# Splitting the first block's layer-norm application between GpSimd and ScalarE, and reordering the first two units' matmuls

A Trainium2 kernel in raw Bass, reviewed for correctness before it was run.

## The reference

~~~python
import numpy as np
import jax
import jax.numpy as jnp
def _softmax(x, axis=-1):
    return jax.nn.softmax(x, axis=axis)
def _gelu(x):
    return jax.nn.gelu(x, approximate=True)
def _silu(x):
    return jax.nn.silu(x)
def _sigmoid(x):
    return jax.nn.sigmoid(x)
def _layernorm(x, axis=-1, eps=1e-05):
    m = jnp.mean(x, axis=axis, keepdims=True)
    v = jnp.var(x, axis=axis, keepdims=True)
    return (x - m) / jnp.sqrt(v + eps)
def _scatter_add(tgt, idx, src, axis=0):
    return tgt.at[idx].add(src)
def _segment_sum(src, seg, n):
    return jax.ops.segment_sum(src, seg, n)
kernel_name = 'mk_adj_preln_d1_adj_r2_e95156'
def setup_inputs(seed: int=0):
    np.random.seed(seed)
    _w = jnp.asarray
    def _rec_inputs():
        import jax
        import jax.numpy as jnp
        _gk = jax.random.key(seed)
        x = -0.0005207 + 1.001 * jax.random.normal(jax.random.fold_in(_gk, 1), (4096, 128), jnp.float32)
        _w = (1.0 + jnp.arange(4096, dtype=jnp.float32)) ** (-0.5)
        _w = _w / _w.mean()
        _pij = jnp.clip(0.000488281 * _w[:, None] * _w[None, :], 0.0, 1.0)
        _a = jax.random.uniform(jax.random.fold_in(_gk, 2), (4096, 4096)) < _pij
        _a = jnp.logical_or(_a, jnp.eye(4096, dtype=bool))
        _af = _a.astype(jnp.float32)
        _af = _af * jax.random.uniform(jax.random.fold_in(_gk, 3), (4096, 4096), jnp.float32, 0.05, 1)
        adj = _af
        return (x, adj)
    x, adj = _rec_inputs()
    def _L0_gnn_setup():
        import jax, jax.numpy as jnp
        import numpy as np
        N = 4096
        D = 128
        L = 3
        def _cxin_conv(x, a, eps, W, b):
            ax = a @ x
            h = ax + (1.0 + eps[0]) * ax
            for i in range(L):
                h = jax.nn.relu(h @ W[i].T + b[i])
            return h
        key = jax.random.key(seed)
        ks = jax.random.split(key, 8)
        s = 1.0 / np.sqrt(D)
        return {'x1': jax.random.normal(ks[0], (N, D), jnp.float32), 'x2': jax.random.normal(ks[1], (N, D), jnp.float32), 'G1': jax.random.uniform(ks[2], (N, N), jnp.float32), 'G2': jax.random.uniform(ks[3], (N, N), jnp.float32), 'eps1': jnp.zeros((1,), jnp.float32), 'eps2': jnp.zeros((1,), jnp.float32), 'W1': jax.random.normal(ks[4], (L, D, D), jnp.float32) * s, 'b1': jnp.zeros((L, D), jnp.float32), 'W2': jax.random.normal(ks[5], (L, D, D), jnp.float32) * s, 'b2': jnp.zeros((L, D), jnp.float32), 'Wm': jax.random.normal(ks[6], (D, 2 * D), jnp.float32) * (1.0 / np.sqrt(2 * D)), 'bm': jnp.zeros((D,), jnp.float32)}
    _L0_gnn_all = _L0_gnn_setup()
    _L0_gnn_in = {k: v for k, v in _L0_gnn_all.items() if k in ('x2', 'eps1', 'eps2', 'W1', 'b1', 'W2', 'b2', 'Wm', 'bm')}
    del _L0_gnn_all
    return {'x': x, 'adj': adj, 'L0_gnn_x2': _L0_gnn_in['x2'], 'L0_gnn_eps1': _L0_gnn_in['eps1'], 'L0_gnn_eps2': _L0_gnn_in['eps2'], 'L0_gnn_W1': _L0_gnn_in['W1'], 'L0_gnn_b1': _L0_gnn_in['b1'], 'L0_gnn_W2': _L0_gnn_in['W2'], 'L0_gnn_b2': _L0_gnn_in['b2'], 'L0_gnn_Wm': _L0_gnn_in['Wm'], 'L0_gnn_bm': _L0_gnn_in['bm']}
def reference(x, adj, L0_gnn_x2, L0_gnn_eps1, L0_gnn_eps2, L0_gnn_W1, L0_gnn_b1, L0_gnn_W2, L0_gnn_b2, L0_gnn_Wm, L0_gnn_bm):
    import jax
    import jax.numpy as jnp
    def _L0_gnn_ref(x1, x2, G1, G2, eps1, eps2, W1, b1, W2, b2, Wm, bm):
        import jax, jax.numpy as jnp
        import numpy as np
        N = 4096
        D = 128
        L = 3
        def _cxin_conv(x, a, eps, W, b):
            ax = a @ x
            h = ax + (1.0 + eps[0]) * ax
            for i in range(L):
                h = jax.nn.relu(h @ W[i].T + b[i])
            return h
        out1 = _cxin_conv(x1, G1, eps1, W1, b1)
        out2 = _cxin_conv(x2, G2, eps2, W2, b2)
        merged = jnp.concatenate((out1, out2), axis=1)
        return merged @ Wm.T + bm
    h = jnp.maximum(_layernorm(x, axis=-1), 0.0)
    x = x + _L0_gnn_ref(h, L0_gnn_x2, adj, adj, L0_gnn_eps1, L0_gnn_eps2, L0_gnn_W1, L0_gnn_b1, L0_gnn_W2, L0_gnn_b2, L0_gnn_Wm, L0_gnn_bm)
    return x
_drawn_inputs = setup_inputs
def setup_inputs(seed=0):
    import zlib
    import numpy as np
    out = dict(_drawn_inputs(seed))
    spreads = {'L0_gnn_b1': (0.0, 0.1), 'L0_gnn_b2': (0.0, 0.1), 'L0_gnn_bm': (0.0, 0.1)}
    factors = {}
    for name, (base, spread) in spreads.items():
        noise = np.random.default_rng([zlib.crc32(name.encode()), seed]).standard_normal(out[name].shape)
        drawn = base * np.exp(spread * noise) if base else spread * noise
        out[name] = jnp.asarray(drawn.astype(out[name].dtype))
    for name, factor in factors.items():
        out[name] = (out[name] * factor).astype(out[name].dtype)
    return out
~~~

## The kernel before

This version passed the check below.

~~~python
from contextlib import ExitStack
import concourse.bass as bass
from concourse import mybir
def gnn_layer_kernel(nc, adj_tiles, adj_first, adj_second, x_tiles, x2_tiles, x_t, w_t, bias_t, eps, out_t):
    F32 = mybir.dt.float32
    F32R = mybir.dt.float32r
    ALU = mybir.AluOpType
    ACT = mybir.ActivationFunctionType
    UNITS_ALL, P, UNIT_COLS = adj_tiles.shape
    D = x_t.shape[0]
    N = x_t.shape[1]
    CW = 512
    JB = UNIT_COLS // CW
    CHUNKS = N // CW
    U = UNITS_ALL // CHUNKS
    BLOCKS = N // P
    RING = 4
    LAYERS = 3
    STEPS = LAYERS + 1
    MATS = 2 * LAYERS + 2
    LN_EPS = 1e-5
    BRANCH_ORDER = (1, 0)
    FIRST_BRANCH = BRANCH_ORDER[0]
    assert U % RING == 0 and U == 8
    PIECES = ((1, 1, 1, 1), (2, 2))
    X_SLOTS = 4
    WARM_UP = 15
    OPENING = [(u, c) for u in range(U - 2) for c in range(2)]
    OPENING += [(u, c) for c in range(2) for u in (U - 2, U - 1)]
    USED_AFTER = [OPENING.index((U - 1, c)) + 1 for c in range(2)]
    TURN = 2
    LAYER_AFTER = {1: 0, 3: 1, 5: 2}
    MERGE_AFTER = 6
    OPERAND_AFTER = {1: 0, 3: 1, 5: 2, 7: 3}
    TURN_LAYER_AFTER = {0: (0, 2), 2: (1, 0), 3: (1, 1), 4: (1, 2)}
    TURN_MERGE_AFTER = {1: 0, 5: 1}
    TURN_OPERAND_AFTER = {3: (0, 2), 4: (0, 3), 5: (1, 0), 6: (1, 1), 7: (1, 2)}
    LAST = CHUNKS - 1
    LAST_LAYER_AFTER = {0: 0, 1: 1, 2: 2}
    LAST_MERGE_AFTER = 3
    LAST_OPERAND_AFTER = {1: 0, 3: 1, 4: 2, 5: 3}
    SPLIT_FROM = 4
    ACT_QUARTERS, DVE_QUARTERS = (0, 2), (1, 3)
    QUARTERS = 4
    QUARTER = CW // QUARTERS
    with ExitStack() as ctx:
        def sb(name, shape, dt=F32):
            return ctx.enter_context(nc.sbuf_tensor(name, shape, dt))
        def bank(name):
            return ctx.enter_context(nc.psum_tensor(name, [P, CW], F32))
        def sem(name):
            return ctx.enter_context(nc.semaphore(name))
        adj_raw = sb("adj_raw", [P, RING, UNIT_COLS])
        adj_hi = sb("adj_hi", [P, RING, UNIT_COLS], F32R)
        adj_lo = sb("adj_lo", [P, RING, UNIT_COLS], F32R)
        feat_hi = sb("feat_hi", [P, 2, BLOCKS, D], F32R)
        feat_lo = sb("feat_lo", [P, 2, BLOCKS, D], F32R)
        x_rows = sb("x_rows", [P, X_SLOTS, JB, D])
        x2_rows = sb("x2_rows", [P, X_SLOTS, JB, D])
        stats = sb("stats", [P, JB, 6])
        mean_var = sb("mean_var", [P, JB, 2])
        var_eps = sb("var_eps", [P, JB])
        std = sb("std", [P, JB])
        rstd0 = sb("rstd0", [P, JB])
        newton = sb("newton", [P, JB])
        rstd = sb("rstd", [P, JB])
        shift = sb("shift", [P, JB])
        w_raw = sb("w_raw", [P, MATS, D])
        w_hi = sb("w_hi", [P, MATS, D], F32R)
        w_lo = sb("w_lo", [P, MATS, D], F32R)
        bias = sb("bias", [P, MATS - 1])
        eps_sb = sb("eps_sb", [P, 2])
        ax_scale = sb("ax_scale", [P, 2])
        root_of_zero = sb("root_of_zero", [P, 1])
        zeros = sb("zeros", [P, CW], mybir.dt.bfloat16)
        act_f = sb("act_f", [P, 2, CW])
        act_hi = sb("act_hi", [P, 2, CW], F32R)
        act_lo = sb("act_lo", [P, 2, CW], F32R)
        x_res = sb("x_res", [P, CW])
        y_sb = sb("y_sb", [P, CW])
        acc = [bank(f"acc{b}") for b in range(2)]
        hidden = [bank(f"hidden{b}") for b in range(2)]
        merged = bank("merged")
        second_acc = [bank(f"second_acc{b}") for b in range(2)]
        hidden_quarter = [hidden[0], second_acc[0], hidden[1], second_acc[1]]
        merged_pair = [merged, bank("merged_pair")]
        raw_loaded = [sem(f"raw_loaded{s}") for s in range(RING)]
        fine_loaded = [sem(f"fine_loaded{i}") for i in range(sum(len(p) - 1 for p in PIECES))]
        x_loaded = [sem(f"x_loaded{s}") for s in range(X_SLOTS)]
        x2_loaded = [sem(f"x2_loaded{s}") for s in range(X_SLOTS)]
        w_loaded = sem("w_loaded")
        bias_loaded = sem("bias_loaded")
        eps_loaded = sem("eps_loaded")
        res_loaded = sem("res_loaded")
        out_stored = sem("out_stored")
        hi_made = sem("hi_made")
        lo_made = sem("lo_made")
        fine_hi_made = sem("fine_hi_made")
        fine_lo_made = sem("fine_lo_made")
        zeros_made = sem("zeros_made")
        unit_used = sem("unit_used")
        stats_step = sem("stats_step")
        var_made = sem("var_made")
        std_made = sem("std_made")
        rstd_made = sem("rstd_made")
        feat1_hi_made = sem("feat1_hi_made")
        relu_made = sem("relu_made")
        feat2_hi_made = sem("feat2_hi_made")
        feat1_lo_made = sem("feat1_lo_made")
        feat2_lo_made = sem("feat2_lo_made")
        w_hi_made = sem("w_hi_made")
        w_lo_made = sem("w_lo_made")
        scale_made = sem("scale_made")
        first_acc_done = sem("first_acc_done")
        hidden_done = [sem(f"hidden_done{b}") for b in range(2)]
        act_hi_made = [sem(f"act_hi_made{b}") for b in range(2)]
        act_f_made = [sem(f"act_f_made{b}") for b in range(2)]
        act_lo_made = [sem(f"act_lo_made{b}") for b in range(2)]
        merged_done = sem("merged_done")
        y_made = sem("y_made")
        quarter_f_made = [sem(f"quarter_f_made{q}") for q in range(QUARTERS)]
        quarter_done = [sem(f"quarter_done{q}") for q in range(QUARTERS)]
        pair_y_made = [sem(f"pair_y_made{p}") for p in range(2)]
        pair_stored = [sem(f"pair_stored{p}") for p in range(2)]
        def f32(ap):
            return ap.bitcast(F32)
        def piece(s, i):
            at = sum(PIECES[s][:i])
            return range(at, at + PIECES[s][i]), (None if i == len(PIECES[s]) - 1
                                                  else sum(len(p) - 1 for p in PIECES[:s]) + i)
        def quarter(q):
            return slice(q * QUARTER, (q + 1) * QUARTER)
        def pair(p):
            return slice(2 * p * QUARTER, 2 * (p + 1) * QUARTER)
        first, late = BRANCH_ORDER
        block = ctx.enter_context(nc.Block())
        @block.sync
        def _(sp):
            def load_unit(c, u):
                sp.wait_ge(lo_made, c * U + (u + 1 - RING))
                sp.dma_start(adj_raw[:, u % RING, :], adj_tiles[c * U + u]).then_inc(raw_loaded[u % RING], 16)
            def load_x(u):
                if u >= X_SLOTS:
                    sp.wait_ge(feat1_lo_made, u + 1 - X_SLOTS)
                sp.dma_start(x_rows[:, u % X_SLOTS], x_tiles[u]).then_inc(x_loaded[u % X_SLOTS], 16)
            def load_x2(u):
                if u >= X_SLOTS:
                    sp.wait_ge(feat2_lo_made, u + 1 - X_SLOTS)
                sp.dma_start(x2_rows[:, u % X_SLOTS], x2_tiles[u]).then_inc(x2_loaded[u % X_SLOTS], 16)
            for s, (u, c) in enumerate(OPENING):
                if s == len(PIECES):
                    sp.wait_ge(fine_loaded[1], 16)
                if c == 0:
                    load_x2(u)
                    load_x(u)
                if s < len(PIECES):
                    source = (adj_first, adj_second)[s]
                    for i in range(len(PIECES[s])):
                        js, n = piece(s, i)
                        cols = slice(js.start * CW, js.stop * CW)
                        done = raw_loaded[s] if n is None else fine_loaded[n]
                        sp.dma_start(adj_raw[:, s, cols], source[i]).then_inc(done, 16)
                else:
                    if s >= RING:
                        sp.wait_ge(lo_made, s + 1 - RING)
                    sp.dma_start(adj_raw[:, s % RING, :], adj_tiles[c * U + u]).then_inc(raw_loaded[s % RING], 16)
                if s == len(OPENING) - 4:
                    sp.dma_start(w_raw[:, :, :], w_t).then_inc(w_loaded, 16)
                    sp.dma_start(bias[:, :], bias_t).then_inc(bias_loaded, 16)
                    sp.dma_start(eps_sb[:, :], eps.partition_broadcast(P)).then_inc(eps_loaded, 16)
            with sp.Fori(TURN, CHUNKS) as c:
                for u in range(U):
                    load_unit(c, u)
            sp.wait_ge(pair_y_made[0], 1)
            sp.dma_start(out_t[:, N - CW:N - 2 * QUARTER], y_sb[:, pair(0)]).then_inc(pair_stored[0], 16)
            sp.wait_ge(pair_stored[0], 16)
            sp.wait_ge(pair_stored[1], 16)
        @block.gpsimd
        def _(pool):
            for u in range(U):
                rows = slice(u * JB, (u + 1) * JB)
                pool.wait_ge(x2_loaded[u % X_SLOTS], 16 * (u // X_SLOTS + 1))
                pool.wait_ge(feat2_hi_made, u + 1)
                nc.gpsimd.tensor_tensor(feat_lo[:, 1, rows, :], x2_rows[:, u % X_SLOTS], f32(feat_hi[:, 1, rows, :]),
                                        ALU.subtract).then_inc(feat2_lo_made, 1)
                pool.wait_ge(feat1_hi_made, u + 1)
                pool.wait_ge(relu_made, u + 1)
                nc.gpsimd.tensor_tensor(feat_lo[:, 0, rows, :], x_rows[:, u % X_SLOTS], f32(feat_hi[:, 0, rows, :]),
                                        ALU.subtract).then_inc(feat1_lo_made, 1)
            pool.dma_start(x_res[:, :], x_t[:, 0:CW]).then_inc(res_loaded, 16)
            with pool.Fori(0, CHUNKS - 1) as c:
                pool.wait_ge(y_made, c + 1)
                pool.dma_start(out_t[:, bass.ds(c * CW, CW)], y_sb[:, :]).then_inc(out_stored, 16)
                pool.wait_ge(out_stored, 16 * (c + 1))
                pool.dma_start(x_res[:, :], x_t[:, bass.ds(c * CW + CW, CW)]).then_inc(res_loaded, 16)
            pool.wait_ge(out_stored, 16 * (CHUNKS - 1))
        @block.scalar
        def _(act):
            def high_of_unit(c, u):
                act.wait_ge(raw_loaded[u % RING], 16 * (c * (U // RING) + (u // RING + 1)))
                act.wait_ge(unit_used, c * U + (u + 1 - RING))
                nc.scalar.activation(adj_hi[:, u % RING, :], adj_raw[:, u % RING, :], ACT.Copy).then_inc(hi_made, 1)
            def source(m, k, b):
                if k > 0:
                    act.wait_ge(hidden_done[b], m * LAYERS + k)
                    return hidden[b], dict(func=ACT.Relu, bias=bias[:, b * LAYERS + k - 1:b * LAYERS + k])
                if b == FIRST_BRANCH:
                    act.wait_ge(first_acc_done, m + 1)
                else:
                    act.wait_ge(unit_used, USED_AFTER[m] if isinstance(m, int) and m < TURN else m * U + U)
                if isinstance(m, int) and m == 1:
                    act.wait_ge(merged_done, 1)
                return (second_acc if isinstance(m, int) and m == 1 else acc)[b], dict(func=ACT.Identity, scale=ax_scale[:, b:b + 1])
            def branch_operand(m, k, b):
                src, how = source(m, k, b)
                nc.scalar.activation(act_hi[:, b, :], src[:, :], **how).then_inc(act_hi_made[b], 1)
                nc.scalar.activation(act_f[:, b, :], src[:, :], **how).then_inc(act_f_made[b], 1)
            def operand(m, k):
                for b in BRANCH_ORDER:
                    branch_operand(m, k, b)
            def piece_high(s, i):
                js, n = piece(s, i)
                cols = slice(js.start * CW, js.stop * CW)
                act.wait_ge(raw_loaded[s] if n is None else fine_loaded[n], 16)
                nc.scalar.activation(adj_hi[:, s, cols], adj_raw[:, s, cols], ACT.Copy).then_inc(
                    hi_made if n is None else fine_hi_made, 1)
            def high_of_opening(s):
                if s < len(PIECES):
                    for i in range(len(PIECES[s])):
                        piece_high(s, i)
                    return
                act.wait_ge(raw_loaded[s % RING], 16 * (s // RING + 1))
                if s >= RING:
                    act.wait_ge(unit_used, s + 1 - RING)
                nc.scalar.activation(adj_hi[:, s % RING, :], adj_raw[:, s % RING, :], ACT.Copy).then_inc(hi_made, 1)
            def high_of_x2(u):
                act.wait_ge(x2_loaded[u % X_SLOTS], 16 * (u // X_SLOTS + 1))
                nc.scalar.activation(feat_hi[:, 1, u * JB:(u + 1) * JB, :], x2_rows[:, u % X_SLOTS],
                                     ACT.Copy).then_inc(feat2_hi_made, 1)
            def std_of_x(u):
                act.wait_ge(var_made, u + 1)
                nc.scalar.activation(std[:, :], var_eps[:, :], ACT.Sqrt).then_inc(std_made, 1)
            def rectify(u):
                act.wait_ge(rstd_made, u + 1)
                for j in range(JB):
                    xs = x_rows[:, u % X_SLOTS, j, :]
                    last = nc.scalar.activation(xs, xs, ACT.Relu, bias=shift[:, j:j + 1], scale=rstd[:, j:j + 1])
                last.then_inc(relu_made, 1)
                act.wait_ge(relu_made, u + 1)
                nc.scalar.activation(feat_hi[:, 0, u * JB:(u + 1) * JB, :], x_rows[:, u % X_SLOTS],
                                     ACT.Copy).then_inc(feat1_hi_made, 1)
            act.wait_ge(zeros_made, 1)
            nc.scalar.activation(root_of_zero[:, :], zeros[:, 0:1], ACT.Sqrt)
            for u in range(U - 2):
                high_of_x2(u)
                std_of_x(u)
                high_of_opening(2 * u)
                high_of_opening(2 * u + 1)
                rectify(u)
            for u in (U - 2, U - 1):
                high_of_x2(u)
                std_of_x(u)
                high_of_opening(OPENING.index((u, 0)))
                rectify(u)
            for u in (U - 2, U - 1):
                high_of_opening(OPENING.index((u, 1)))
            act.wait_ge(w_loaded, 16)
            nc.scalar.activation(w_hi[:, :, :], w_raw[:, :, :], ACT.Copy).then_inc(w_hi_made, 1)
            act.wait_ge(bias_loaded, 16)
            act.wait_ge(scale_made, 1)
            branch_operand(0, 0, first)
            high_of_unit(TURN, 0)
            branch_operand(0, 0, late)
            high_of_unit(TURN, 1)
            operand(0, 1)
            for u in range(2, U):
                high_of_unit(TURN, u)
                if u in TURN_OPERAND_AFTER:
                    operand(*TURN_OPERAND_AFTER[u])
            operand(1, STEPS - 1)
            with act.Fori(TURN + 1, LAST) as c:
                for u in range(U):
                    high_of_unit(c, u)
                    if u in OPERAND_AFTER:
                        operand(c - 1, OPERAND_AFTER[u])
            for u in range(U):
                high_of_unit(LAST, u)
                if u in LAST_OPERAND_AFTER:
                    operand(LAST - 1, LAST_OPERAND_AFTER[u])
            for k in range(STEPS):
                branch_operand(LAST, k, first)
            act.wait_ge(unit_used, CHUNKS * U)
            for q in range(QUARTERS):
                nc.scalar.activation(act_f[:, late, quarter(q)], acc[late][:, quarter(q)], ACT.Identity,
                                     scale=ax_scale[:, late:late + 1]).then_inc(quarter_f_made[q], 1)
            for l in range(LAYERS):
                for q in ACT_QUARTERS:
                    act.wait_ge(quarter_done[q], l + 1)
                    nc.scalar.activation(act_f[:, late, quarter(q)], hidden_quarter[q][:, 0:QUARTER], ACT.Relu,
                                         bias=bias[:, late * LAYERS + l:late * LAYERS + l + 1]).then_inc(
                                             quarter_f_made[q], 1)
            act.wait_ge(pair_y_made[1], 1)
            act.dma_start(out_t[:, N - 2 * QUARTER:N], y_sb[:, pair(1)]).then_inc(pair_stored[1], 16)
            act.wait_ge(pair_stored[1], 16)
        @block.vector
        def _(dve):
            chain = [0]
            def step(ins):
                chain[0] += 1
                ins.then_inc(stats_step, 1)
                dve.wait_ge(stats_step, chain[0])
            def low_of_unit(c, u):
                dve.wait_ge(raw_loaded[u % RING], 16 * (c * (U // RING) + (u // RING + 1)))
                dve.wait_ge(hi_made, c * U + (u + 1))
                dve.wait_ge(unit_used, c * U + (u + 1 - RING))
                nc.vector.tensor_tensor(adj_lo[:, u % RING, :], adj_raw[:, u % RING, :], f32(adj_hi[:, u % RING, :]),
                                        ALU.subtract).then_inc(lo_made, 1)
            def low_of_branch(m, k, b):
                dve.wait_ge(act_hi_made[b], m * STEPS + (k + 1))
                dve.wait_ge(act_f_made[b], m * STEPS + (k + 1))
                nc.vector.tensor_tensor(act_lo[:, b, :], act_f[:, b, :], f32(act_hi[:, b, :]),
                                        ALU.subtract).then_inc(act_lo_made[b], 1)
            def low_of_operand(m, k):
                for b in BRANCH_ORDER:
                    low_of_branch(m, k, b)
            def result(m):
                dve.wait_ge(merged_done, m + 1)
                dve.wait_ge(res_loaded, 16 * (m + 1))
                nc.vector.scalar_tensor_tensor(y_sb[:, :], merged[:, :], bias[:, MATS - 2:MATS - 1], x_res[:, :],
                                               ALU.add, ALU.add).then_inc(y_made, 1)
            def variances(u):
                dve.wait_ge(x_loaded[u % X_SLOTS], 16 * (u // X_SLOTS + 1))
                for j in range(JB):
                    last = nc.vector.bn_stats(stats[:, j, :], x_rows[:, u % X_SLOTS, j, :])
                step(last)
                for j in range(JB):
                    last = nc.vector.bn_aggr(mean_var[:, j, :], stats[:, j, :])
                step(last)
                nc.vector.tensor_scalar(var_eps[:, :], mean_var[:, :, 1], LN_EPS, None, ALU.add).then_inc(var_made, 1)
            def scale_and_shift(u):
                r0, nt = rstd0[:, :], newton[:, :]
                dve.wait_ge(std_made, u + 1)
                step(nc.vector.reciprocal(r0, std[:, :]))
                step(nc.vector.tensor_tensor(nt, r0, r0, ALU.mult))
                step(nc.vector.scalar_tensor_tensor(nt, nt, -0.5, var_eps[:, :], ALU.mult, ALU.mult))
                step(nc.vector.scalar_tensor_tensor(rstd[:, :], nt, 1.5, r0, ALU.add, ALU.mult))
                nc.vector.scalar_tensor_tensor(shift[:, :], mean_var[:, :, 0], -1.0, rstd[:, :],
                                               ALU.mult, ALU.mult).then_inc(rstd_made, 1)
            def piece_low(s, i):
                js, n = piece(s, i)
                cols = slice(js.start * CW, js.stop * CW)
                if n is None:
                    dve.wait_ge(raw_loaded[s], 16)
                    dve.wait_ge(hi_made, s + 1)
                else:
                    dve.wait_ge(fine_loaded[n], 16)
                    dve.wait_ge(fine_hi_made, n + 1)
                nc.vector.tensor_tensor(adj_lo[:, s, cols], adj_raw[:, s, cols], f32(adj_hi[:, s, cols]),
                                        ALU.subtract).then_inc(lo_made if n is None else fine_lo_made, 1)
            def low_of_opening(s):
                if s < len(PIECES):
                    for i in range(len(PIECES[s])):
                        piece_low(s, i)
                    return
                dve.wait_ge(raw_loaded[s % RING], 16 * (s // RING + 1))
                dve.wait_ge(hi_made, s + 1)
                if s >= RING:
                    dve.wait_ge(unit_used, s + 1 - RING)
                nc.vector.tensor_tensor(adj_lo[:, s % RING, :], adj_raw[:, s % RING, :], f32(adj_hi[:, s % RING, :]),
                                        ALU.subtract).then_inc(lo_made, 1)
            nc.vector.memset(zeros[:, :], 0.0).then_inc(zeros_made, 1)
            for u in range(U - 2):
                variances(u)
                scale_and_shift(u)
                low_of_opening(2 * u)
                low_of_opening(2 * u + 1)
            for u in (U - 2, U - 1):
                variances(u)
                scale_and_shift(u)
                low_of_opening(OPENING.index((u, 0)))
            for u in (U - 2, U - 1):
                low_of_opening(OPENING.index((u, 1)))
            dve.wait_ge(w_hi_made, 1)
            nc.vector.tensor_tensor(w_lo[:, :, :], w_raw[:, :, :], f32(w_hi[:, :, :]),
                                    ALU.subtract).then_inc(w_lo_made, 1)
            dve.wait_ge(eps_loaded, 16)
            dve.wait_ge(bias_loaded, 16)
            nc.vector.tensor_scalar(ax_scale[:, :], eps_sb[:, :], 1.0, 1.0, ALU.add, ALU.add).then_inc(scale_made, 1)
            low_of_branch(0, 0, first)
            low_of_unit(TURN, 0)
            low_of_branch(0, 0, late)
            low_of_unit(TURN, 1)
            low_of_operand(0, 1)
            for u in range(2, U):
                low_of_unit(TURN, u)
                if u in TURN_OPERAND_AFTER:
                    if TURN_OPERAND_AFTER[u] == (1, 0):
                        result(0)
                    low_of_operand(*TURN_OPERAND_AFTER[u])
            low_of_operand(1, STEPS - 1)
            result(1)
            with dve.Fori(TURN + 1, LAST) as c:
                for u in range(U):
                    low_of_unit(c, u)
                    if u in OPERAND_AFTER:
                        low_of_operand(c - 1, OPERAND_AFTER[u])
                result(c - 1)
            for u in range(U):
                low_of_unit(LAST, u)
                if u in LAST_OPERAND_AFTER:
                    low_of_operand(LAST - 1, LAST_OPERAND_AFTER[u])
            result(LAST - 1)
            for k in range(STEPS):
                low_of_branch(LAST, k, first)
            for l in range(LAYERS):
                for q in DVE_QUARTERS:
                    dve.wait_ge(quarter_done[q], l + 1)
                    nc.vector.tensor_scalar(act_f[:, late, quarter(q)], hidden_quarter[q][:, 0:QUARTER],
                                            bias[:, late * LAYERS + l:late * LAYERS + l + 1], 0.0,
                                            ALU.add, ALU.max).then_inc(quarter_f_made[q], 1)
            dve.wait_ge(res_loaded, 16 * CHUNKS)
            for p in range(2):
                for q in (2 * p, 2 * p + 1):
                    dve.wait_ge(quarter_done[q], LAYERS + 1)
                nc.vector.scalar_tensor_tensor(y_sb[:, pair(p)], merged_pair[p][:, 0:2 * QUARTER],
                                               bias[:, MATS - 2:MATS - 1], x_res[:, pair(p)],
                                               ALU.add, ALU.add).then_inc(pair_y_made[p], 1)
        @block.tensor
        def _(pe):
            def product(out, lhs_hi, lhs_lo, rhs_hi, rhs_lo, start, stop, lo_ready):
                nc.tensor.matmul(out, lhs_lo, rhs_hi, start=start, stop=False)
                nc.tensor.matmul(out, lhs_hi, rhs_hi, start=False, stop=False)
                if lo_ready is not None:
                    pe.wait_ge(*lo_ready)
                return nc.tensor.matmul(out, lhs_hi, rhs_lo, start=False, stop=stop)
            def columns(u, j):
                return u % RING, slice(j * CW, (j + 1) * CW)
            def opening_bank(c, b):
                return (second_acc if c else acc)[b]
            def pieces_aggregate(s, b):
                u, c = OPENING[s]
                out = opening_bank(c, b)
                parts = range(len(PIECES[s]))
                def add(feat, adj, i):
                    for j in piece(s, i)[0]:
                        slot, cols = columns(s, j)
                        last = nc.tensor.matmul(out[:, :], feat[:, b, u * JB + j, :], adj[:, slot, cols],
                                                start=(u == 0 and j == 0 and feat is feat_hi and adj is adj_hi), stop=False)
                    return last
                def low_ready(i):
                    n = piece(s, i)[1]
                    if n is None:
                        pe.wait_ge(lo_made, s + 1)
                    else:
                        pe.wait_ge(fine_lo_made, n + 1)
                pe.wait_ge(feat2_hi_made if b else feat1_hi_made, u + 1)
                if b == first:
                    for i in parts:
                        n = piece(s, i)[1]
                        if n is None:
                            pe.wait_ge(hi_made, s + 1)
                        else:
                            pe.wait_ge(fine_hi_made, n + 1)
                        add(feat_hi, adj_hi, i)
                        if i == 0:
                            pe.wait_ge(feat2_lo_made, u + 1)
                        add(feat_lo, adj_hi, i)
                        if i > 0:
                            low_ready(i - 1)
                            add(feat_hi, adj_lo, i - 1)
                    low_ready(parts[-1])
                    add(feat_hi, adj_lo, parts[-1])
                else:
                    for i in parts:
                        add(feat_hi, adj_hi, i)
                    for i in parts:
                        add(feat_hi, adj_lo, i)
                    pe.wait_ge(feat1_lo_made, u + 1)
                    for i in parts:
                        last = add(feat_lo, adj_hi, i)
                    signal(u, b, last)
            def opening_aggregate(s, b):
                u, c = OPENING[s]
                out = opening_bank(c, b)
                pe.wait_ge(hi_made, s + 1)
                pe.wait_ge(feat2_hi_made if b else feat1_hi_made, u + 1)
                pe.wait_ge(feat2_lo_made if b else feat1_lo_made, u + 1)
                for j in range(JB):
                    slot, cols = columns(s, j)
                    last = product(out[:, :], feat_hi[:, b, u * JB + j, :], feat_lo[:, b, u * JB + j, :],
                                   adj_hi[:, slot, cols], adj_lo[:, slot, cols],
                                   start=False, stop=(u == U - 1 and j == JB - 1),
                                   lo_ready=(lo_made, s + 1) if j == 0 else None)
                signal(u, b, last)
            def aggregate(c, u, b):
                if u == 0:
                    pe.wait_ge(act_f_made[b], 1 if isinstance(c, int) and c == TURN else (c - 1) * STEPS + 1)
                pe.wait_ge(hi_made, c * U + (u + 1))
                for j in range(JB):
                    s, cols = columns(u, j)
                    last = product(acc[b][:, :], feat_hi[:, b, u * JB + j, :], feat_lo[:, b, u * JB + j, :],
                                   adj_hi[:, s, cols], adj_lo[:, s, cols],
                                   start=(u == 0 and j == 0), stop=(u == U - 1 and j == JB - 1),
                                   lo_ready=(lo_made, c * U + (u + 1)) if j == 0 else None)
                signal(u, b, last)
            def signal(u, b, last):
                if b != FIRST_BRANCH:
                    last.then_inc(unit_used, 1)
                elif u == U - 1:
                    last.then_inc(first_acc_done, 1)
            def branch_layer(m, l, b):
                w = b * LAYERS + l
                pe.wait_ge(act_hi_made[b], m * STEPS + (l + 1))
                pe.wait_ge(act_f_made[b], m * STEPS + (l + 1))
                product(hidden[b][:, :], w_hi[:, w, :], w_lo[:, w, :], act_hi[:, b, :], act_lo[:, b, :],
                        start=True, stop=True,
                        lo_ready=(act_lo_made[b], m * STEPS + (l + 1))).then_inc(hidden_done[b], 1)
            def layer(m, l):
                if isinstance(m, int) and m == 0 and l == 0:
                    pe.wait_ge(w_hi_made, 1)
                    pe.wait_ge(w_lo_made, 1)
                for b in BRANCH_ORDER:
                    branch_layer(m, l, b)
            def merge(m):
                for b in BRANCH_ORDER:
                    w = 2 * LAYERS + b
                    pe.wait_ge(act_hi_made[b], m * STEPS + STEPS)
                    last = product(merged[:, :], w_hi[:, w, :], w_lo[:, w, :], act_hi[:, b, :], act_lo[:, b, :],
                                   start=(b == BRANCH_ORDER[0]), stop=(b == BRANCH_ORDER[1]), lo_ready=(act_lo_made[b], m * STEPS + STEPS))
                last.then_inc(merged_done, 1)
            def last_merge_of_first():
                w, ready = 2 * LAYERS + first, LAST * STEPS + STEPS
                pe.wait_ge(act_hi_made[first], ready)
                for p in range(2):
                    product(merged_pair[p][:, 0:2 * QUARTER], w_hi[:, w, :], w_lo[:, w, :], act_hi[:, first, pair(p)],
                            act_lo[:, first, pair(p)], start=True, stop=False,
                            lo_ready=(act_lo_made[first], ready) if p == 0 else None)
            def quarter_layer(l, q):
                pe.wait_ge(quarter_f_made[q], l + 1)
                nc.tensor.matmul(hidden_quarter[q][:, 0:QUARTER], w_raw[:, late * LAYERS + l, :],
                                 act_f[:, late, quarter(q)], start=True, stop=True).then_inc(quarter_done[q], 1)
            def quarter_merge(q):
                pe.wait_ge(quarter_f_made[q], LAYERS + 1)
                at = (q % 2) * QUARTER
                nc.tensor.matmul(merged_pair[q // 2][:, at:at + QUARTER], w_raw[:, 2 * LAYERS + late, :],
                                 act_f[:, late, quarter(q)], start=False, stop=(q % 2 == 1)).then_inc(quarter_done[q], 1)
            pe.wait_ge(zeros_made, 1)
            for _ in range(WARM_UP):
                nc.tensor.matmul(merged[:, :], zeros[:, 0:P], zeros[:, :], start=True, stop=True)
            for s in range(0, len(OPENING), 2):
                for b in BRANCH_ORDER:
                    for at in (s, s + 1):
                        if at < len(PIECES):
                            pieces_aggregate(at, b)
                        else:
                            opening_aggregate(at, b)
                    if s == len(OPENING) - 2:
                        layer(0, 0 if b == first else 1)
            for u in range(U):
                for b in BRANCH_ORDER:
                    aggregate(TURN, u, b)
                if u in TURN_LAYER_AFTER:
                    layer(*TURN_LAYER_AFTER[u])
                if u in TURN_MERGE_AFTER:
                    merge(TURN_MERGE_AFTER[u])
            with pe.Fori(TURN + 1, LAST) as c:
                for u in range(U):
                    for b in BRANCH_ORDER:
                        aggregate(c, u, b)
                    if u in LAYER_AFTER:
                        layer(c - 1, LAYER_AFTER[u])
                    if u == MERGE_AFTER:
                        merge(c - 1)
            for u in range(SPLIT_FROM):
                for b in BRANCH_ORDER:
                    aggregate(LAST, u, b)
                if u in LAST_LAYER_AFTER:
                    layer(LAST - 1, LAST_LAYER_AFTER[u])
                if u == LAST_MERGE_AFTER:
                    merge(LAST - 1)
            for u in range(SPLIT_FROM, U):
                aggregate(LAST, u, first)
            for u in range(SPLIT_FROM, U):
                aggregate(LAST, u, late)
                if u < U - 1:
                    branch_layer(LAST, u - SPLIT_FROM, first)
            last_merge_of_first()
            for l in range(LAYERS):
                for q in range(QUARTERS):
                    quarter_layer(l, q)
            for q in range(QUARTERS):
                quarter_merge(q)
def kernel(x, adj, L0_gnn_x2, L0_gnn_eps1, L0_gnn_eps2, L0_gnn_W1, L0_gnn_b1, L0_gnn_W2, L0_gnn_b2, L0_gnn_Wm,
           L0_gnn_bm):
    import numpy as np
    import concourse.bacc as bacc
    from concourse import mybir
    from concourse.bass_utils import run_bass_kernel_spmd
    P, CW, JB = 128, 512, 4
    x, adj, x2 = np.asarray(x), np.asarray(adj), np.asarray(L0_gnn_x2)
    n, d = x.shape
    units = n // (P * JB)
    def rows(a):
        return np.ascontiguousarray(a.reshape(units, JB, P, d).transpose(0, 2, 1, 3))
    adj_tiles = adj.reshape(n // CW, CW, units, JB, P).transpose(0, 2, 4, 3, 1)
    adj_units = adj_tiles.reshape(n // CW * units, P, JB, CW)
    ins = {
        "adj_first": adj_units[0].transpose(1, 0, 2),
        "adj_second": adj_units[units].reshape(P, 2, JB // 2 * CW).transpose(1, 0, 2),
        "adj_tiles": adj_tiles.reshape(n // CW * units, P, JB * CW),
        "x_tiles": rows(x),
        "x2_tiles": rows(x2),
        "x_t": x.T,
        "w_t": np.concatenate([np.asarray(L0_gnn_W1).transpose(2, 0, 1), np.asarray(L0_gnn_W2).transpose(2, 0, 1),
                               np.asarray(L0_gnn_Wm).reshape(d, 2, d).transpose(2, 1, 0)], axis=1),
        "bias_t": np.concatenate([np.asarray(L0_gnn_b1), np.asarray(L0_gnn_b2),
                                  np.asarray(L0_gnn_bm).reshape(1, d)]).T,
        "eps": np.concatenate([np.asarray(L0_gnn_eps1), np.asarray(L0_gnn_eps2)]),
    }
    ins = {k: np.ascontiguousarray(v) for k, v in ins.items()}
    nc = bacc.Bacc("TRN2", target_bir_lowering=False, num_devices=1)
    aps = {k: nc.dram_tensor(k, v.shape, mybir.dt.from_np(v.dtype), kind="ExternalInput").ap() for k, v in ins.items()}
    out_t = nc.dram_tensor("out_t", (d, n), mybir.dt.float32, kind="ExternalOutput").ap()
    gnn_layer_kernel(nc, out_t=out_t, **aps)
    r = run_bass_kernel_spmd(nc, [ins], core_ids=[0])
    return r.results[0]["out_t"].T
~~~

## The change

The change shortens the opening of the pipeline. For the first block of x, GpSimd applies the scale and shift, ScalarE needs a single Relu pass to make the high half, and GpSimd then rectifies in place and makes the low half. ScalarE now splits the second adjacency unit right after that one activation. TensorE now finishes both branches of the first unit before it starts the second, so it can work while that second unit is still arriving.

~~~diff
--- before.py
+++ after.py
@@ -104,8 +104,9 @@
         std_made = sem("std_made")
         rstd_made = sem("rstd_made")
         feat1_hi_made = sem("feat1_hi_made")
         relu_made = sem("relu_made")
+        first_norm_made = sem("first_norm_made")
         feat2_hi_made = sem("feat2_hi_made")
         feat1_lo_made = sem("feat1_lo_made")
         feat2_lo_made = sem("feat2_lo_made")
         w_hi_made = sem("w_hi_made")
@@ -176,14 +177,29 @@
             sp.wait_ge(pair_stored[0], 16)
             sp.wait_ge(pair_stored[1], 16)
         @block.gpsimd
         def _(pool):
-            for u in range(U):
+            def low_of_x2(u):
                 rows = slice(u * JB, (u + 1) * JB)
                 pool.wait_ge(x2_loaded[u % X_SLOTS], 16 * (u // X_SLOTS + 1))
                 pool.wait_ge(feat2_hi_made, u + 1)
                 nc.gpsimd.tensor_tensor(feat_lo[:, 1, rows, :], x2_rows[:, u % X_SLOTS], f32(feat_hi[:, 1, rows, :]),
                                         ALU.subtract).then_inc(feat2_lo_made, 1)
+            low_of_x2(0)
+            pool.wait_ge(x_loaded[0], 16)
+            pool.wait_ge(rstd_made, 1)
+            for j in range(JB):
+                last = nc.gpsimd.tensor_scalar(x_rows[:, 0, j, :], x_rows[:, 0, j, :], rstd[:, j:j + 1],
+                                               shift[:, j:j + 1], ALU.mult, ALU.add)
+            last.then_inc(first_norm_made, 1)
+            pool.wait_ge(feat1_hi_made, 1)
+            nc.gpsimd.tensor_scalar(x_rows[:, 0], x_rows[:, 0], 0.0, None, ALU.max).then_inc(relu_made, 1)
+            pool.wait_ge(relu_made, 1)
+            nc.gpsimd.tensor_tensor(feat_lo[:, 0, 0:JB, :], x_rows[:, 0], f32(feat_hi[:, 0, 0:JB, :]),
+                                    ALU.subtract).then_inc(feat1_lo_made, 1)
+            for u in range(1, U):
+                low_of_x2(u)
+                rows = slice(u * JB, (u + 1) * JB)
                 pool.wait_ge(feat1_hi_made, u + 1)
                 pool.wait_ge(relu_made, u + 1)
                 nc.gpsimd.tensor_tensor(feat_lo[:, 0, rows, :], x_rows[:, u % X_SLOTS], f32(feat_hi[:, 0, rows, :]),
                                         ALU.subtract).then_inc(feat1_lo_made, 1)
@@ -250,9 +266,15 @@
                 nc.scalar.activation(feat_hi[:, 0, u * JB:(u + 1) * JB, :], x_rows[:, u % X_SLOTS],
                                      ACT.Copy).then_inc(feat1_hi_made, 1)
             act.wait_ge(zeros_made, 1)
             nc.scalar.activation(root_of_zero[:, :], zeros[:, 0:1], ACT.Sqrt)
-            for u in range(U - 2):
+            high_of_x2(0)
+            std_of_x(0)
+            high_of_opening(0)
+            act.wait_ge(first_norm_made, 1)
+            nc.scalar.activation(feat_hi[:, 0, 0:JB, :], x_rows[:, 0], ACT.Relu).then_inc(feat1_hi_made, 1)
+            high_of_opening(1)
+            for u in range(1, U - 2):
                 high_of_x2(u)
                 std_of_x(u)
                 high_of_opening(2 * u)
                 high_of_opening(2 * u + 1)
@@ -546,15 +568,15 @@
                                  act_f[:, late, quarter(q)], start=False, stop=(q % 2 == 1)).then_inc(quarter_done[q], 1)
             pe.wait_ge(zeros_made, 1)
             for _ in range(WARM_UP):
                 nc.tensor.matmul(merged[:, :], zeros[:, 0:P], zeros[:, :], start=True, stop=True)
-            for s in range(0, len(OPENING), 2):
+            for at in range(len(PIECES)):
+                for b in BRANCH_ORDER:
+                    pieces_aggregate(at, b)
+            for s in range(2, len(OPENING), 2):
                 for b in BRANCH_ORDER:
                     for at in (s, s + 1):
-                        if at < len(PIECES):
-                            pieces_aggregate(at, b)
-                        else:
-                            opening_aggregate(at, b)
+                        opening_aggregate(at, b)
                     if s == len(OPENING) - 2:
                         layer(0, 0 if b == first else 1)
             for u in range(U):
                 for b in BRANCH_ORDER:
~~~

## The check

The check is the build for the chip, then a run in the instruction-level simulator with its race detector on. The run must end, and the outputs must be finite and agree with the reference within bounds. The ways it can end:

A. it passes
B. a data race: two accesses to the same memory (SBUF, PSUM or DRAM) that nothing orders, a PSUM bank conflict among them
C. a semaphore race: a wait that different increments can meet, or an increment or clear that is not ordered with a wait and can change what the wait sees
D. deadlock or hang: instructions wait on each other for ever, whether the build finds the cycle, the simulator stops, or the run times out
E. NaN or inf turns up in an output or on the way
F. wrong values: finite, but they differ from the reference by more than the check allows
G. a read of memory that was never written or still holds another tile's data, or an access out of bounds
H. the build refuses the kernel: no space, an operand or instruction that the hardware rules do not allow, or a check of the builder such as low-precision accumulation
I. the chip stops the program with an error

## The review, before the run

**x_rows slot 0.**
- DVE reads it in `bn_stats`. GpSimd overwrites it only after `pool.wait_ge(rstd_made, 1)`.
- ScalarE reads it after `act.wait_ge(first_norm_made, 1)`. The increment sits on the last of four in-order instructions, as in the old `rectify`.
- GpSimd's in-place max waits for `feat1_hi_made` 1, so ScalarE has finished reading.
- The reload in `load_x(4)` waits for `feat1_lo_made` 1, which follows the subtraction. Safe.

**rstd, shift.** GpSimd now reads them for block 0. DVE rewrites them for block 1 only after `std_made` 2. ScalarE issues that after waiting on `first_norm_made`, so the chain is closed.

**feat_hi, feat_lo.** ScalarE writes relu(x) rounded to F32R, and GpSimd subtracts it from the fp32 relu(x). `feat1_hi_made` is still incremented only by ScalarE and `feat1_lo_made` only by GpSimd. Safe.

**PE order.** `OPENING[0]` and `OPENING[1]` use different banks (`acc`, `second_acc`), and each has one start per branch. The late branch of a unit still follows the first branch of that unit, which has waited for every high and low piece. `unit_used` still rises for s = 0, then s = 1, so later thresholds are unchanged.

**Deadlock.** ScalarE holds unit 1 until `first_norm_made`. That needs `rstd_made` 1, then `std_made` 1, which ScalarE issued earlier. PE's wait for `feat1_lo_made` 1 needs only the GpSimd chain. There is no cycle.

**Build and numerics.** The operands are plain SBUF fp32, and both pointer scalars share a dtype. Multiply then add instead of a fused form changes only rounding. One extra semaphore is no problem: the core has 256, of which some are reserved.

**relu_made deserves the least trust.** Before, ScalarE alone incremented it, so value n meant block n−1 was rectified. Now block 0's increment comes from GpSimd: `nc.gpsimd.tensor_scalar(x_rows[:, 0], x_rows[:, 0], 0.0, None, ALU.max).then_inc(relu_made, 1)`. Block 1's still comes from ScalarE, through `last.then_inc(relu_made, 1)` in `rectify(1)`.

Right after its own max, GpSimd executes `pool.wait_ge(relu_made, 1)`. The question is whether anything holds ScalarE's block 1 increment until that wait has passed.

After issuing `feat1_hi_made` 1, ScalarE passes these waits:
- `high_of_opening(1)`: fine and raw DMA semaphores.
- `high_of_x2(1)`: `x2_loaded[1]`.
- `std_of_x(1)`: `var_made` 2, from DVE.
- `high_of_opening(2)` and `(3)`: `raw_loaded` only, because `unit_used` is waited on only for s >= 4.
- `rectify(1)`: `rstd_made` 2, from DVE.

DVE on that path waits for DMAs, `hi_made`, `fine_hi_made`, `std_made` and its own `stats_step`. SP's loads for s = 2 and 3 and for block 1 wait on nothing from GpSimd beyond this point. The latest GpSimd event ScalarE knows is `first_norm_made`, which precedes the max.

The two increments are therefore unordered, and either can take `relu_made` from 0 to 1. If ScalarE's lands first, GpSimd's wait passes before its max has completed, and the subtraction may read unrectified x. In time the max is short and ScalarE has several large copies first, so values should come out right. A detector working from ordering would still object.

The other waits hold. ScalarE's wait for 2 needs both increments, and GpSimd's wait for 2 follows its own. A private semaphore for the GpSimd max would remove the ambiguity.

A: 0.24, B: 0.07, C: 0.60, D: 0.02, E: 0.01, F: 0.02, G: 0.01, H: 0.02, I: 0.01

Forecast: C

## The result

The version failed with a semaphore race.

~~~text
SemaphoreRace: Activation (I-309) increments semaphore 132:relu_made from 1 to 2 and is not ordered after Pool (I-207)'s wait for it >= 1, which can be met by Pool (I-205) (incremented it to 1) and also by this update: on hardware the wait may pass after either.
~~~

## The repair

A later version passed the same check. Against the failing version:

~~~diff
--- before.py
+++ after.py
@@ -106,6 +106,7 @@
         feat1_hi_made = sem("feat1_hi_made")
         relu_made = sem("relu_made")
         first_norm_made = sem("first_norm_made")
+        first_relu_made = sem("first_relu_made")
         feat2_hi_made = sem("feat2_hi_made")
         feat1_lo_made = sem("feat1_lo_made")
         feat2_lo_made = sem("feat2_lo_made")
@@ -192,15 +193,15 @@
                                                shift[:, j:j + 1], ALU.mult, ALU.add)
             last.then_inc(first_norm_made, 1)
             pool.wait_ge(feat1_hi_made, 1)
-            nc.gpsimd.tensor_scalar(x_rows[:, 0], x_rows[:, 0], 0.0, None, ALU.max).then_inc(relu_made, 1)
-            pool.wait_ge(relu_made, 1)
+            nc.gpsimd.tensor_scalar(x_rows[:, 0], x_rows[:, 0], 0.0, None, ALU.max).then_inc(first_relu_made, 1)
+            pool.wait_ge(first_relu_made, 1)
             nc.gpsimd.tensor_tensor(feat_lo[:, 0, 0:JB, :], x_rows[:, 0], f32(feat_hi[:, 0, 0:JB, :]),
                                     ALU.subtract).then_inc(feat1_lo_made, 1)
             for u in range(1, U):
                 low_of_x2(u)
                 rows = slice(u * JB, (u + 1) * JB)
                 pool.wait_ge(feat1_hi_made, u + 1)
-                pool.wait_ge(relu_made, u + 1)
+                pool.wait_ge(relu_made, u)
                 nc.gpsimd.tensor_tensor(feat_lo[:, 0, rows, :], x_rows[:, u % X_SLOTS], f32(feat_hi[:, 0, rows, :]),
                                         ALU.subtract).then_inc(feat1_lo_made, 1)
             pool.dma_start(x_res[:, :], x_t[:, 0:CW]).then_inc(res_loaded, 16)
@@ -262,7 +263,7 @@
                     xs = x_rows[:, u % X_SLOTS, j, :]
                     last = nc.scalar.activation(xs, xs, ACT.Relu, bias=shift[:, j:j + 1], scale=rstd[:, j:j + 1])
                 last.then_inc(relu_made, 1)
-                act.wait_ge(relu_made, u + 1)
+                act.wait_ge(relu_made, u)
                 nc.scalar.activation(feat_hi[:, 0, u * JB:(u + 1) * JB, :], x_rows[:, u % X_SLOTS],
                                      ACT.Copy).then_inc(feat1_hi_made, 1)
             act.wait_ge(zeros_made, 1)
~~~

## Which parts matter

Each of these was run through the same check:

- only the part of the repair at lines 109 to 109 (from `feat2_hi_made = sem("feat2_hi_made")`) of the failing version: failed with a semaphore race, as before
- only the part of the repair at lines 203 to 203 (from `pool.wait_ge(relu_made, u + 1)`) of the failing version: failed with a semaphore race, as before
- only the part of the repair at lines 265 to 265 (from `act.wait_ge(relu_made, u + 1)`) of the failing version: failed with a semaphore race, as before
- the repair without its part at lines 195 to 196 (from `nc.gpsimd.tensor_scalar(x_rows[:, 0], x_rows[:, 0], 0.0, None, ALU.max`) of the failing version: failed with a semaphore race, as before
- the repair without its part at lines 203 to 203 (from `pool.wait_ge(relu_made, u + 1)`) of the failing version: deadlocked ("DeadlockException: Deadlock detected! / simulate(): machine quiescent with 32 timeline(s) still parked — deadlock: /   core 0 I-1670: parked on DeviceAcquire { device: Engine { engine: PE, component: WAIT_STAGE }, role: OTHER, parts: DeviceParts { mask: 65535, mode: 0 } }")
- the repair without its part at lines 265 to 265 (from `act.wait_ge(relu_made, u + 1)`) of the failing version: deadlocked ("DeadlockException: Deadlock detected! / simulate(): machine quiescent with 13 timeline(s) still parked — deadlock: /   core 0 I-1333: parked on SemWait { wait: SyncWait { sync_type: semaphore, id: 131, ant_name: Some("feat1_hi_made"), wait_mode: sem_ge_imm, wait_value: Some(2), wait_reg: None }, receive_overhead_ns: 12 }")

## Why

**The fault.** Two engines increment `relu_made`, and nothing orders the second increment after a wait that only the first was meant to satisfy.

For block 0, GpSimd rectifies in place with `nc.gpsimd.tensor_scalar(x_rows[:, 0], x_rows[:, 0], 0.0, None, ALU.max).then_inc(relu_made, 1)`. It then runs `pool.wait_ge(relu_made, 1)` before the subtraction. From block 1 on, ScalarE increments the same semaphore through `last.then_inc(relu_made, 1)` in `rectify(u)`.

The instructions in the message can be counted out. Pool I-205 takes the semaphore to 1, so it is the max, and I-207 carries the wait for 1. Activation I-309 takes it from 1 to 2. ScalarE no longer runs `rectify(0)`, and every later `rectify` follows `act.wait_ge(relu_made, u + 1)` for u = 1, so I-309 is the increment in `rectify(1)`.

**Why nothing orders them.** The last GpSimd event that ScalarE has waited for by then is `first_norm_made`, which precedes the max. Its remaining waits up to that increment are:
- the DMA semaphores in `high_of_opening(1)`, `high_of_x2(1)`, `high_of_opening(2)` and `high_of_opening(3)`;
- `var_made` 2 and `rstd_made` 2 from DVE.

DVE's own waits on the path to those two values are for DMAs, ScalarE and its own steps, not for GpSimd. ScalarE's increment could therefore take `relu_made` from 0 to 1 and release GpSimd's wait before the max has finished. In the run Pool came first, as "from 1 to 2" shows. The checker objects that the order is not guaranteed.

**What removes it.** Lines 195 to 196 give the max and its wait a private semaphore, `first_relu_made`. Only GpSimd increments it, so the wait can be met only by the max. The repair without these lines failed with the semaphore race as before, so this repair needs them. This is a cure: the wait now proves what it was meant to prove.

The declaration supplies the name and does nothing alone; that run still raced.

**The two lowered thresholds.** With GpSimd's increment moved away, `relu_made` receives seven increments, from blocks 1 to 7, and reaches u at block u. Waits for `u + 1` must become waits for `u`. Neither line alone removed the race. Each is needed once the increment has moved:
- Without line 265, ScalarE in `rectify(1)` raises the semaphore to 1 and next waits for 2. The only remaining source of 2 is `rectify(2)`, later in ScalarE's own code, so ScalarE waits for itself. The Copy that would bring `feat1_hi_made` to 2 stands after that wait, which fits the parked wait in the message.
- Without line 203, GpSimd's trip u waits for the increment of `rectify(u + 1)`. By count it lags one block until u = 7, where it waits for 8 and only 7 ever come. The subtraction that would raise `feat1_lo_made` to 8 stands after that wait, and PE's `opening_aggregate(13, 0)` needs that 8. The message names a parked PE but not this semaphore, so this last step rests on the count.

**Unrelated.** The repair leaves `first_norm_made`, ScalarE's single Relu pass and the new matmul order as they were, and the repaired version passed.

**Not settled.** Lines 195 to 196 with only the declaration were not run; by the count above that version would stop at line 265. Keeping the shared semaphore and making ScalarE wait for a later GpSimd event was not run either.

## On a chip

Harm cannot be ruled out but is unlikely. From the code, if ScalarE's increment landed first, GpSimd could subtract from unrectified x and put wrong values in `feat_lo`; but after `feat1_hi_made` ScalarE must first copy three 2048-element units, over 5 µs at the per-element rate on the Trainium skill's page "ScalarE: Activation LUTs", while the max covers 512 elements per partition. Even then, whether the read would be stale is not shown: the skill's "GPSIMD Engine Reference" reports stale reads only across cores, and here each core reads its own partitions.

## The review in hindsight

The review forecast the right letter and the right pair of increments. The deciding step was listing every wait ScalarE passes between `feat1_hi_made` 1 and the increment in `rectify(1)`, then concluding: "The latest GpSimd event ScalarE knows is `first_norm_made`, which precedes the max." It did not let the likely timing stand in for an order, and it kept apart the risk to values and the checker's objection.

One real gap is in its remedy: "A private semaphore for the GpSimd max would remove the ambiguity." That is true of the race but incomplete. The waits `pool.wait_ge(relu_made, u + 1)` and `act.wait_ge(relu_made, u + 1)` counted GpSimd's increment, and leaving either unchanged deadlocked. Counting seven remaining increments against a wait for 8 would have shown this.

## What to carry to other kernels

When work moves from one engine to another, list each semaphore that now has two incrementing engines. For every wait on it, check that no increment beyond the intended ones can meet that wait in their place; a favourable finishing order in the run does not satisfy the check. A private semaphore removed the race here, but recount every remaining wait on the old one, because here each threshold left unlowered led to a deadlock.
